# A change to a kernel

A Trainium2 kernel in raw Bass. Each change is traced through the code before it is run; then its result is given, and at the end why.

## The inputs

From the reference program:

~~~python
kernel_name = 'mk_sandwich_d1_jaxref_r8_6d38cf'
~~~

The reference program's inputs, by name, type and shape:

~~~text
L0_attn_x: float32 [4, 1024, 256]
L0_attn_wq: float32 [256, 2048]
L0_attn_wk: float32 [256, 512]
L0_attn_wv: float32 [256, 64]
L0_attn_wo: float32 [256, 256]
L0_ffn_w_up_q: int32 [1024, 256]
L0_ffn_w_up_scale: float32 [1024, 4]
L0_ffn_b_up: float32 [1024]
L0_ffn_w_up_lora_a: float32 [256, 16]
L0_ffn_w_up_lora_b: float32 [16, 1024]
L0_ffn_w_down_q: int32 [256, 1024]
L0_ffn_w_down_scale: float32 [256, 16]
L0_ffn_b_down: float32 [256]
L0_ffn_w_down_lora_a: float32 [1024, 16]
L0_ffn_w_down_lora_b: float32 [16, 256]
~~~

## The kernel

This version passes the check below. Parts that the changes do not touch are left out, as marked.

~~~python
from contextlib import ExitStack
import numpy as np
import concourse.bass as bass
from concourse import mybir
F32 = mybir.dt.float32
F32R = mybir.dt.float32r
F16 = mybir.dt.float16
BF16 = mybir.dt.bfloat16
I32 = mybir.dt.int32
ALU = mybir.AluOpType
ACT = mybir.ActivationFunctionType
AX_X = mybir.AxisListType.X
P = 128
B, S, D = 4, 1024, 256
NH, NG, DQK, DV = 16, 4, 128, 16
REP = NH // NG
WIN, FRONT = 64, 32
HID, RANK = 1024, 16
QBLK = 64
THETA = 10000.0
EPS = 1e-5
CH = 512
NC = B * S // CH
HALVES = S // CH
KC = D // P
HC = HID // P
BLK = CH // WIN
KEYS = 2 * WIN + FRONT
SLOTS = NG * BLK // 2
VP = 3 * (DV + 1)
PSCALE = 2.0 ** 14
MASKED = -1e30
ROPES = NG * (REP + 1)
ROPE_ORDER = ([("k", 0)] + [("q", 0, h) for h in range(REP)] + [("k", 1), ("k", 2)]
              + [("q", g, h) for g in (1, 2) for h in range(REP)] + [("k", 3)]
              + [("q", 3, h) for h in range(REP)])
ROPE_AT = {tile: n for n, tile in enumerate(ROPE_ORDER)}
PER_CHUNK = {"rope": ROPES, "vt": 1, "vw": 1, "vf": 1, "ot": 2, "wo": 2, "xa": 2, "up": 8,
             "down": 2, "xn": 2, "wt": 3, "wu": 4, "wd": 4}
def rope(*tile):
    return ("rope", ROPE_AT[tile])
NOW, NEXT, LAST, SETUP = 0, 1, -1, "setup"
JOBS = {
    0: [(NOW, rope("q", 1, 0)), (NOW, rope("q", 1, 1))],
    1: [(NOW, ("vw", 0)), (NOW, ("vf", 0)), (NOW, rope("q", 1, 2))],
    2: [(NOW, rope("q", 1, 3))],
    3: [(LAST, ("ot", 0)), (LAST, ("ot", 1))],
    4: [(LAST, ("wo", 0)), (LAST, ("wo", 1)), (NOW, rope("q", 2, 0))],
    5: [(NOW, rope("q", 2, 1)), (NOW, rope("q", 2, 2))],
    6: [(NOW, rope("q", 2, 3)), (NOW, rope("k", 3))],
    7: [(LAST, ("xa", 0)), (LAST, ("xa", 1))],
    8: [(LAST, ("up", 0)), (NOW, rope("q", 3, 0)), (LAST, ("up", 1)), (NOW, rope("q", 3, 1))],
    9: [(LAST, ("up", 2)), (NOW, rope("q", 3, 2)), (LAST, ("up", 3)), (NOW, rope("q", 3, 3))],
    10: [(NEXT, ("xn", 0)), (NEXT, ("xn", 1)), (LAST, ("down", 0))],
    11: [(LAST, ("up", 4)), (LAST, ("up", 5)), (NEXT, rope("k", 0))],
    12: [(LAST, ("up", 6)), (LAST, ("up", 7)), (NEXT, rope("q", 0, 0))],
    13: [(NEXT, rope("q", 0, 1)), (NEXT, rope("q", 0, 2))],
    14: [(NEXT, rope("q", 0, 3)), (LAST, ("down", 1))],
    15: [(NEXT, ("vt", 0)), (NEXT, rope("k", 1)), (NEXT, rope("k", 2))],
}
SETUP_JOBS = {3: [("wt", 0), ("wt", 1), ("wt", 2)], 5: [("wu", 0)], 6: [("wu", 1)], 7: [("wu", 2)],
              8: [("wu", 3)], 10: [("wd", 0)], 11: [("wd", 1)], 12: [("wd", 2)], 13: [("wd", 3)]}
PROLOGUE = [(NEXT, ("xn", 0)), (NEXT, ("xn", 1)), (NEXT, rope("k", 0))] + [
    (NEXT, rope("q", 0, h)) for h in range(REP)] + [
    (NEXT, ("vt", 0)), (NEXT, rope("k", 1)), (NEXT, rope("k", 2))]
EPILOGUE = [(LAST, ("ot", 0)), (LAST, ("ot", 1)), (LAST, ("wo", 0)), (LAST, ("wo", 1)),
            (LAST, ("xa", 0)), (LAST, ("xa", 1))] + [(LAST, ("up", n)) for n in range(4)] + [
            (LAST, ("down", 0))] + [(LAST, ("up", n)) for n in range(4, 8)] + [(LAST, ("down", 1))]
FLUSH = (3, 7, 10, 15)
BANKS = 3
LN = 5
FIRST, MIDDLE, FINAL = "first", "middle", "final"
def jobs_of(body, slot):
    found = [j for j in JOBS[slot] if not (body == FIRST and j[0] == LAST)
             and not (body == FINAL and j[0] == NEXT)]
    if body == FIRST:
        found = [(SETUP, j) for j in SETUP_JOBS.get(slot, [])] + found
    return found
def plan_banks(jobs, before):
    n, plan = len(jobs), []
    held = dict(enumerate(before))
    for i, job in enumerate(jobs):
        bank = (i - n) % BANKS
        plan.append((job, bank, held.get(bank)))
        held[bank] = job
    return plan, [held[b] for b in range(BANKS)]
def older(jobs):
    return [(label if label == SETUP else label - 1, job) for label, job in jobs]
def build(nc, x, wq, wk, wv, wo, up_q, up_scale, b_up, up_a, up_b, down_q, down_scale, b_down,
          down_a, down_b, tables, mask01, mask2, ident32, ident16, out):
    ctx = ExitStack()
    with ctx:
        def sb(name, shape, dt=F32):
            return ctx.enter_context(nc.sbuf_tensor(name, shape, dt))
        def sem(name):
            return ctx.enter_context(nc.semaphore(name))
# ... lines 97 to 101 left out
        wdn_hl = [sb(f"wdn_{p}", [P, HC, D], F32R) for p in "hl"]
# ... lines 103 to 105 left out
        bdn = sb("bdn", [P, D])
# ... lines 107 to 111 left out
        xa = sb("xa", [P, 4, D])
# ... lines 113 to 118 left out
        vt = sb("vt", [4 * DV, WIN + CH])
# ... lines 120 to 132 left out
        x2_hl = [sb(f"x2_{p}", [P, HC, CH // 2], F32R) for p in "hl"]
# ... lines 134 to 136 left out
        yo = scratch[:, 2048:3072].rearrange("p (t d) -> p t d", t=4)
# ... lines 138 to 156 left out
        ring = [ctx.enter_context(nc.psum_tensor(f"ring{b}", [P, CH], F32)) for b in range(BANKS)]
        ps_s = ctx.enter_context(nc.psum_tensor("ps_s", [P, 2, 512], F32))
        ps_t = ctx.enter_context(nc.psum_tensor("ps_t", [P, 1024], F32))
        ps_v = ctx.enter_context(nc.psum_tensor("ps_v", [P, 512], F32))
        done = {k: sem(f"{k}_done") for k in PER_CHUNK}
        high = {k: sem(f"{k}_high") for k in ("xn", "ot", "xa", "wu", "wd", "vw", "vf")}
        taken = {k: sem(f"{k}_taken") for k in PER_CHUNK}
# ... lines 164 to 180 left out
        ln_step = [sem(f"ln{i}_steps") for i in range(4)]
# ... lines 182 to 186 left out
        x2l_done = sem("hidden_low_done")
        y_norm = sem("network_normalised")
        x1_free = sem("x1_free")
        stored = [sem(f"stored{i}") for i in range(2)]
# ... lines 191 to 203 left out
        WSEQ = ["wk", "wq0", "wv", "wq1", "wq2", "wq3", "wo"]
        x_v = x.rearrange("b (c t p) d -> (b c) p t d", p=P, t=4)
        out_v = out.rearrange("b (c f t p) d -> (b c) f p t d", p=P, f=2, t=2)
        def count(c, label, kind, n):
            if label == SETUP:
                return n + 1
            per = PER_CHUNK[kind]
            return c * per + (label * per + n + 1)
        def half_of(c, label):
            return (c + label) % HALVES
        def sets(c, n):
            return c * SLOTS + (n + 1)
        def over_chunks(e, body_of):
            body_of(0, FIRST)
            with e.Fori(1, NC - 1) as c:
                body_of(c, MIDDLE)
            body_of(NC - 1, FINAL)
        def planned(body):
            jobs = [j for n in range(SLOTS) for j in jobs_of(body, n)]
            plan, tail = plan_banks(jobs, older(PROLOGUE[-BANKS:]))
            by_slot, at = [], 0
            for n in range(SLOTS):
                k = len(jobs_of(body, n))
                by_slot.append(plan[at:at + k])
                at += k
            return by_slot, tail
# ... lines 230 to 232 left out
        def held(e, q, value):
            e.wait_ge(q, value)
            e.sem_inc(gates[e.engine], 1)
# ... lines 236 to 238 left out
            def load_x(c, waited):
                if waited:
                    sp.wait_ge(done["xn"], count(c, NOW, "xn", 1))
                    sp.dma_start(xa[:, :, :], x_v[bass.ds(c + 1, 1)].rearrange("a p t d -> p (a t) d")).then_inc(ld_x, 16)
                else:
                    sp.dma_start(xa[:, :, :], x_v[0]).then_inc(ld_x, 16)
            def load_tables(c, label):
                src = tables[bass.ds(half_of(c, label), 1)] if not isinstance(c, int) else \
                    tables[half_of(c, label):half_of(c, label) + 1]
                sp.dma_start(cs[:, :, :], src.rearrange("a p t n -> p (a t) n")).then_inc(ld_cs, 16)
            def load_masks(c, label):
                src = mask01[bass.ds(half_of(c, label), 1)] if not isinstance(c, int) else \
                    mask01[half_of(c, label):half_of(c, label) + 1]
                sp.dma_start(m01[:, :, :], src.rearrange("a p t n -> p (a t) n")).then_inc(ld_m, 16)
            def load_wq(g):
                if g >= 2:
                    sp.wait_ge(w_lo, WSEQ.index(f"wq{g - 2}") + 1)
                sp.dma_start(wq_st[:, g % 2, :, :],
                             wq.rearrange("(k p) n -> p k n", p=P)[:, :, g * 512:(g + 1) * 512]
                             ).then_inc(ld_w[f"wq{g}"], 16)
            def store(c, f):
                sp.wait_ge(x1_free, c * 2 + (f - 2 + 2))
                at = out_v[bass.ds(c - 1, 1), f].rearrange("a p t d -> p (a t) d")
                sp.dma_start(at, yo[:, 2 * f:2 * f + 2, :]).then_inc(stored[f], 16)
# ... lines 263 to 287 left out
            def setup_loads_late():
                sp.wait_ge(w_lo, len(WSEQ))
                sp.dma_start(deq.bitcast(I32).rearrange("p (k n) -> p k n", k=HC),
                             up_q.rearrange("(k p) n -> p k n", p=P)).then_inc(ld_w["upq"], 16)
                sp.wait_ge(padded, 1)
                sp.dma_start(upb_st[0:RANK, :], up_b).then_inc(ld_w["rank"], 16)
                sp.dma_start(dnb_st[0:RANK, :], down_b).then_inc(ld_w["rank"], 16)
            def setup_loads_last():
                sp.wait_ge(done["wu"], 4)
                sp.dma_start(deq.bitcast(I32).rearrange("p (k n) -> p k n", k=KC),
                             down_q.rearrange("(k p) n -> p k n", p=P)).then_inc(ld_w["downq"], 16)
            def body_of(c, body):
                if body != FINAL:
                    load_x(c, True)
                if body == FIRST:
                    setup_loads_late()
                    setup_loads_last()
                else:
                    sp.wait_ge(x1_free, c * 2 - 1)
                    sp.dma_start(x1, x_v[bass.ds(c - 1, 1)].rearrange("a p t d -> p (a t) d")
                                 ).then_inc(ld_x1, 16)
                if body != FINAL:
                    sp.wait_ge(taken["rope"], count(c, NOW, "rope", ROPES - 1))
                    sp.wait_ge(sin_done, count(c, NOW, "rope", ROPES - 1))
                    load_tables(c, NEXT)
                if body != FIRST:
                    store(c, 0)
                if body != FINAL:
                    sp.wait_ge(s_done, sets(c, SLOTS - 4))
                    load_masks(c, NEXT)
                if body != FIRST:
                    store(c, 1)
# ... lines 320 to 328 left out
        def _(pe):
            PASSES = ((0, 0), (0, 1), (1, 0))
            def claim(c, before):
                if before is not None:
                    label, (kind, n) = before
                    held(pe, taken[kind], count(c, label, kind, n))
# ... lines 335 to 354 left out
            def transposes(c, m, body):
                pe.wait_ge(exp_done, sets(c, m))
                if body != FIRST or m:
                    pe.wait_ge(pl_done, sets(c, m - 1))
                for k in range(4):
                    pe.transpose(ps_t[:, k * P:(k + 1) * P], prob[:, k, 0:P], id32[:, :])
                pe.wait_ge(pf_done, sets(c, m))
                pe.transpose(ps_t[:, 4 * P:5 * P], pfront[:, :], id32[:, :]).then_inc(t_done, 1)
# ... lines 363 to 384 left out
            def three_passes(to, terms, start=True):
                for i, (a, b) in enumerate(terms):
                    for j, (pa, pb) in enumerate(PASSES):
                        mm = pe.matmul(to, a[pa], b[pb], start=start and i == 0 and j == 0,
                                       stop=i == len(terms) - 1 and j == len(PASSES) - 1)
                return mm
            def job(c, plan):
# ... lines 392 to 429 left out
                elif kind == "wo":
                    if n == 0:
                        pe.wait_ge(taken["ot"], count(c, label, "ot", 1))
                    for i in range(2):
                        t = 2 * n + i
# ... lines 435 to 441 left out
                elif kind == "up":
                    if n == 0:
                        pe.wait_ge(taken["xa"], count(c, label, "xa", 1))
                    f, h0 = n // 4, 2 * (n % 4)
                    for i in range(2):
                        at = (h0 + i) * P
                        mm = three_passes(to[:, i * 256:(i + 1) * 256],
                                          [([w[:, k, at:at + P] for w in wup_hl],
                                            [o[:, k, f * 256:(f + 1) * 256] for o in ot_hl]) for k in range(KC)])
                elif kind == "down":
                    pe.wait_ge(x2l_done, count(c, label, "up", 4 * n + 3))
                    for i in range(2):
                        mm = three_passes(to[:, i * D:(i + 1) * D],
                                          [([o[:, k, i * P:(i + 1) * P] for o in x2_hl], [w[:, k, :] for w in wdn_hl])
                                           for k in range(HC)])
                elif kind == "wt":
                    pe.wait_ge(ld_w["small"], 96)
                    blocks = [upa_st[:, k, :] for k in range(KC)] if n == 0 else \
                        [dna_st[:, 4 * (n - 1) + k, :] for k in range(4)]
                    for i, a in enumerate(blocks):
                        mm = pe.transpose(to[0:RANK, i * P:(i + 1) * P], a, id32[:, :])
                elif kind == "wu":
                    if n == 0:
                        pe.wait_ge(taken["wt"], 3)
                        pe.wait_ge(ld_w["rank"], 32)
                        pe.wait_ge(deq_done, 1)
# ... lines 468 to 474 left out
                elif kind == "wd":
                    if n == 0:
                        pe.wait_ge(deq_done, 2)
                    for i in range(2):
# ... lines 479 to 481 left out
                        for o in range(KC):
                            t = deq.rearrange("p (k n) -> p k n", k=KC)[:, o, h * P:(h + 1) * P]
                            mm = pe.matmul(to[:, i * D + o * P:i * D + (o + 1) * P], t, id32[:, :],
                                           start=False, stop=True, skip_group_check=True)
                mm.then_inc(done[kind], 1)
            def body_of(c, body):
                slots, _ = planned(body)
                for n in range(SLOTS):
                    scores(c, n, body)
                    if body != FIRST or n >= 1:
                        transposes(c, n - 1, body)
                    if n == 1 and body != FIRST:
                        values(c, n - 2, body)
                    for plan in slots[n]:
                        job(c, plan)
                    if n >= 2 or (n == 0 and body != FIRST):
                        values(c, n - 2, body)
# ... lines 499 to 506 left out
        def hi_lo(kind, n, bank):
            to = ring[bank][:, :]
            if kind == "xn":
                return [t[:, n, :] for t in xt_hl], to
            if kind == "xa":
                return [t[:, n, :] for t in ot_hl], to
            if kind == "ot":
                return [t[:, :, n * 256:(n + 1) * 256].rearrange("p h (b q) -> p b h q", q=WIN) for t in ot_hl], \
                    to.rearrange("p (b h q) -> p b h q", b=4, h=2)
            if kind == "wu":
                return [t[:, n // 2, (n % 2) * 512:(n % 2 + 1) * 512] for t in wup_hl], to
            return [t[:, 2 * n:2 * n + 2, :] for t in wdn_hl], to.rearrange("p (k n) -> p k n", k=2)
# ... lines 519 to 532 left out
        def _(act):
            def exp(c, n):
                act.wait_ge(max_done, sets(c, n))
                if not (isinstance(c, int) and c == 0 and n == 0):
                    act.wait_ge(t_done, sets(c, n - 1))
                for k in range(4):
                    e = nc.scalar.activation(prob[:, k, :],
                                             ps_s[:, k // 2, (k % 2) * KEYS:(k % 2 + 1) * KEYS],
                                             ACT.Exp, bias=nmax[:, n % 2, k:k + 1])
                e.then_inc(exp_done, 1)
            def prob_high(c, m):
                act.wait_ge(t_done, sets(c, m))
                nc.scalar.activation(p_hl[0][:, m % 2, :], ps_t[:, 0:5 * P], ACT.Copy, scale=PSCALE
                                     ).then_inc(ph_done, 1)
            def split_weight(name):
                i = WSEQ.index(name)
                act.wait_ge(ld_w[name], 32 if name == "wo" else 16)
                for src, parts in weight(name):
                    e = nc.scalar.activation(parts[0], src, ACT.Copy)
                e.then_inc(w_hi, 1)
            def item(c, plan):
                (label, (kind, n)), bank, _ = plan
                ps = ring[bank]
                act.wait_ge(done[kind], count(c, label, kind, n))
                if kind == "rope":
                    if not (isinstance(c, int) and c + label == 0 and n < 2):
                        act.wait_ge(rot_done, count(c, label, kind, n - 2))
                    nc.scalar.activation(turned[0:64, n % 2, :], ps[64:128, :], ACT.Copy)
                    nc.scalar.activation(turned[64:128, n % 2, :], ps[0:64, :], ACT.Copy).then_inc(swapped, 1)
                elif kind == "vt":
                    if isinstance(c, int) and c < 0:
                        act.wait_ge(zeroed, 1)
                    else:
                        nc.scalar.activation(vt[:, 0:WIN], vt[:, CH:CH + WIN], ACT.Copy).then_inc(v_carry, 1)
                        act.wait_ge(v_carry, c + (label + 0))
                    nc.scalar.activation(vtf[:, :].rearrange("p (k n) -> p k n", k=4),
                                         ps[0:64, 0:FRONT].unsqueeze(1).broadcast_to([64, 4, FRONT]), ACT.Copy)
                    nc.scalar.activation(vt[:, WIN:], ps[0:64, :], ACT.Copy).then_inc(taken["vt"], 1)
                elif kind == "vw":
                    nc.scalar.activation(vwin[:, :, :, 0:DV], ps[:, :].rearrange("p (w g d) -> p w g d", g=NG, d=DV),
                                         ACT.Copy).then_inc(high["vw"], 1)
                elif kind == "vf":
                    nc.scalar.activation(vfp[:, 0, :], ps[:, 0:64], ACT.Copy).then_inc(high["vf"], 1)
                elif kind == "wo":
                    act.wait_ge(ln_step[1], count(c, label, "wo", n) * LN)
                    for i in range(2):
                        t = 2 * n + i
                        e = nc.scalar.activation(zn[:, t, :], ps[:, i * D:(i + 1) * D], ACT.Identity,
                                                 bias=nmr[:, 1, t:t + 1], scale=rstd[:, 1, t:t + 1])
                    e.then_inc(taken["wo"], 1)
                elif kind == "up":
                    if n >= 2:
                        act.wait_ge(x2l_done, count(c, label, kind, n - 2))
                    for i in range(2):
                        h = 2 * (n % 4) + i
                        e = nc.scalar.activation(x2f[:, n % 2, i * 256:(i + 1) * 256], ps[:, i * 256:(i + 1) * 256],
                                                 ACT.Relu, bias=bup[:, h:h + 1])
                    e.then_inc(taken["up"], 1)
                elif kind == "wt":
                    act.wait_ge(padded, 1)
                    if n == 0:
                        nc.scalar.activation(upa_t[0:RANK, :], ps[0:RANK, 0:256], ACT.Copy).then_inc(taken["wt"], 1)
                    else:
                        nc.scalar.activation(dna_t[0:RANK, (n - 1) * 512:n * 512], ps[0:RANK, :], ACT.Copy
                                             ).then_inc(taken["wt"], 1)
                else:
                    parts, src = hi_lo(kind, n, bank)
                    nc.scalar.activation(parts[0], src, ACT.Copy).then_inc(high[kind], 1)
            def normalise_y(c, label, n):
                act.wait_ge(ln_step[3], count(c, label, "down", n) * LN)
                for i in range(2):
                    t = 2 * n + i
                    e = nc.scalar.activation(yo[:, t, :], yo[:, t, :], ACT.Identity,
                                             bias=nmr[:, 3, t:t + 1], scale=rstd[:, 3, t:t + 1])
                e.then_inc(y_norm, 1)
            def body_of(c, body):
                slots, _ = planned(body)
                for n in range(SLOTS):
                    exp(c, n)
                    if body != FIRST or n:
                        prob_high(c, n - 1)
                    if n:
                        for (label, (kind, k)), _, _ in slots[n - 1]:
                            if kind == "down":
                                normalise_y(c, label, k)
                    for plan in slots[n]:
                        if plan[0][1][0] != "down":
                            item(c, plan)
            act.wait_ge(ld_w["small"], 96)
            for name in ("wk", "wq0", "wv"):
                split_weight(name)
            for plan in prologue:
                item(-1, plan)
            for name in WSEQ[3:]:
                split_weight(name)
            over_chunks(act, body_of)
            prob_high(NC - 1, SLOTS - 1)
            for plan in epilogue:
                if plan[0][1][0] == "down":
                    normalise_y(NC, LAST, plan[0][1][1])
                else:
                    item(NC, plan)
        @block.vector
        def _(dve):
            V = nc.vector
            def maxima(c, n):
                dve.wait_ge(s_done, sets(c, n))
                V.tensor_reduce(nmax[:, n % 2, :].rearrange("p (b r) -> p b r", b=2),
                                ps_s[:, :, 0:2 * KEYS].rearrange("p b (r k) -> p b r k", r=2),
                                AX_X, ALU.max, negate=True).then_inc(max_done, 1)
            def prob_low(c, m):
                dve.wait_ge(ph_done, sets(c, m))
                V.scalar_tensor_tensor(p_hl[1][:, m % 2, :], ps_t[:, 0:5 * P], PSCALE, p_hl[0][:, m % 2, :],
                                       ALU.mult, ALU.subtract).then_inc(pl_done, 1)
            def sum_parts(c, m, body):
                m = m % SLOTS if m >= 0 else m
                g, s = divmod(m % SLOTS, NG)
                dve.wait_ge(pv_done, sets(c, m))
                if s == 0 and not (body == FIRST and m == 0):
                    dve.wait_ge(o_done, c * NG + (m // NG))
                V.tensor_reduce(osum[:, s, :, :], ps_v[:, 0:4 * VP].rearrange("p (k a n) -> p k n a", k=4, a=3),
                                AX_X, ALU.add).then_inc(os_done, 1)
                if s < NG - 1:
                    return
                dve.wait_ge(os_done, sets(c, m))
                all16 = osum[:, :, :, :].rearrange("p s k n -> p (s k) n")
                V.reciprocal(rsum[:, :].unsqueeze(2), all16[:, :, DV:DV + 1]).then_inc(r_done, 1)
                dve.wait_ge(r_done, c * NG + (m // NG + 1))
                if g == 0 and body != FIRST:
                    dve.wait_ge(done["ot"], count(c, LAST, "ot", 1))
                V.tensor_tensor(oall[:, :, g * 32:(g + 1) * 32].rearrange("p b (r d) -> p b r d", r=2),
                                all16[:, :, 0:DV].rearrange("p (b r) d -> p b r d", r=2),
                                rsum[:, :].rearrange("p (b r) -> p b r", r=2).unsqueeze(3).broadcast_to([P, BLK, 2, DV]),
                                ALU.mult).then_inc(o_done, 1)
            def ln_stats(i, srcs, t0, before):
                q, n = ln_step[i], len(srcs)
                for t, src in enumerate(srcs):
                    e = V.bn_stats(st[:, i, t0 + t, :], src)
                e.then_inc(q, 1)
                held(dve, q, before + 1)
                for t in range(n):
                    e = V.bn_aggr(mv[:, i, t0 + t, :], st[:, i, t0 + t, :])
                e.then_inc(q, 1)
                dve.wait_ge(q, before + 2)
                V.tensor_scalar(vareps[:, i, t0:t0 + n].unsqueeze(2), mv[:, i, t0:t0 + n, 1:2], EPS, None,
                                ALU.add).then_inc(q, 1)
                dve.wait_ge(q, before + 4)
                V.scalar_tensor_tensor(nmr[:, i, t0:t0 + n].unsqueeze(2), mv[:, i, t0:t0 + n, 0:1], -1.0,
                                       rstd[:, i, t0:t0 + n].unsqueeze(2), ALU.mult, ALU.mult).then_inc(q, 1)
            def norm_x(c, label):
                dve.wait_ge(ld_x, c * 16 + 16 * (label + 1))
                ln_stats(0, [xa[:, t, :] for t in range(4)], 0, c * LN + LN * label)
                dve.wait_ge(ln_step[0], c * LN + LN * (label + 1))
                for t in range(4):
                    e = V.tensor_scalar(xa[:, t, :], xa[:, t, :], rstd[:, 0, t:t + 1], nmr[:, 0, t:t + 1],
                                        ALU.mult, ALU.add)
                e.then_inc(xn_done, 1)
            def norm_x1(c, f):
                label = LAST
                dve.wait_ge(x1_done, c * 2 + (2 * label + f + 1))
                before = c * (2 * LN) + (2 * label + f) * LN
                ln_stats(2, [x1[:, 2 * f + i, :] for i in range(2)], 2 * f, before)
                dve.wait_ge(ln_step[2], before + LN)
                for i in range(2):
                    t = 2 * f + i
                    e = V.tensor_scalar(zn[:, t, :], x1[:, t, :], rstd[:, 2, t:t + 1], nmr[:, 2, t:t + 1],
                                        ALU.mult, ALU.add)
                e.then_inc(x1n_done, 1)
            def split_weight(name):
                i = WSEQ.index(name)
                dve.wait_ge(w_hi, i + 1)
                for src, parts in weight(name):
                    e = V.tensor_tensor(parts[1], src, parts[0], ALU.subtract)
                e.then_inc(w_lo, 1)
            def dequant(n):
                q, w = (up_q, down_q)[n], deq.bitcast(I32)
                dve.wait_ge(ld_w[("upq", "downq")[n]], 16)
                dve.wait_ge(ld_w["small"], 96)
                tiles, sc = ((HC, scu), (KC, scd))[n]
                wide = 2048 // tiles
                for k in range(tiles):
                    v = w[:, k * wide:(k + 1) * wide].rearrange("p (b n) -> p b n", n=QBLK)
                    o = deq[:, k * wide:(k + 1) * wide].rearrange("p (b n) -> p b n", n=QBLK)
                    e = V.scalar_tensor_tensor(o, v, -7.5, sc[:, k, :].unsqueeze(2).broadcast_to([P, wide // QBLK, QBLK]),
                                               ALU.add, ALU.mult)
                e.then_inc(deq_done, 1)
            def cosines(c, label, n, bank):
                dve.wait_ge(swapped, count(c, label, "rope", n))
                if n == 0:
                    dve.wait_ge(ld_cs, c * 16 + 16 * (label + 1))
                if not (isinstance(c, int) and c + label == 0 and n < 2):
                    dve.wait_ge(rot_done, count(c, label, "rope", n - 2))
                V.tensor_tensor(straight[:, n % 2, :], ring[bank][:, :], cs[:, 0, :], ALU.mult
                                ).then_inc(taken["rope"], 1)
# ... lines 727 to 765 left out
            def item(c, plan):
                (label, (kind, n)), bank, _ = plan
                ps = ring[bank]
                if kind == "rope":
                    cosines(c, label, n, bank)
                elif kind in ("xn", "ot", "xa", "wu", "wd"):
                    dve.wait_ge(high[kind], count(c, label, kind, n))
                    parts, src = hi_lo(kind, n, bank)
                    V.tensor_tensor(parts[1], src, parts[0], ALU.subtract).then_inc(taken[kind], 1)
                elif kind == "vw":
                    b = c * 7
                    dve.wait_ge(high["vw"], count(c, label, kind, n))
                    if not (isinstance(c, int) and c == 0):
                        dve.wait_ge(v_step, b)
                    else:
                        dve.wait_ge(zeroed, 1)
                    rest = vrest.rearrange("p (w g d) -> p w g d", g=NG, d=DV)
                    part = [vwin[:, :, :, i * (DV + 1):i * (DV + 1) + DV] for i in range(3)]
                    V.tensor_tensor(rest, ps[:, :].rearrange("p (w g d) -> p w g d", g=NG, d=DV), part[0],
                                    ALU.subtract).then_inc(taken["vw"], 1)
                    dve.wait_ge(taken["vw"], count(c, label, kind, n))
                    V.tensor_copy(part[1], rest).then_inc(v_step, 1)
                    dve.wait_ge(v_step, b + 1)
                    V.tensor_tensor(part[2], rest, part[1], ALU.subtract).then_inc(v_step, 1)
                elif kind == "vf":
                    b = c * 7
                    dve.wait_ge(high["vf"], count(c, label, kind, n))
                    V.tensor_tensor(vfrest[:, :], ps[:, 0:64], vfp[:, 0, :], ALU.subtract).then_inc(taken["vf"], 1)
                    dve.wait_ge(taken["vf"], count(c, label, kind, n))
                    V.tensor_copy(vfp[:, 1, :], vfrest[:, :]).then_inc(v_step, 1)
                    dve.wait_ge(v_step, b + 3)
                    V.tensor_tensor(vfp[:, 2, :], vfrest[:, :], vfp[:, 1, :], ALU.subtract).then_inc(v_step, 1)
                    dve.wait_ge(v_step, b + 4)
                    half = half_of(c, label)
                    for t in range(4):
                        rows = slice(32 * t, 32 * t + 32)
                        if isinstance(c, int):
                            to = vdiag[rows, half, :, t * VP:(t + 1) * VP]
                        else:
                            to = vdiag[rows, bass.ds(half, 1), :, t * VP:(t + 1) * VP].rearrange("p a g n -> p (a g) n")
                        e = V.tensor_scalar(to.rearrange("p g (a n) -> p g a n", a=3)[:, :, :, 0:DV],
                                            vfp[rows, :, :].rearrange("p a (g d) -> p g a d", g=NG), 1.0, None, ALU.mult)
                    e.then_inc(v_step, 3)
                elif kind == "wo":
                    dve.wait_ge(done["wo"], count(c, label, kind, n))
                    ln_stats(1, [ps[:, i * D:(i + 1) * D] for i in range(2)], 2 * n, count(c, label, kind, n - 1) * LN)
                elif kind == "up":
                    dve.wait_ge(taken["up"], count(c, label, kind, n))
                    V.tensor_copy(x2_hl[0][:, 2 * (n % 4):2 * (n % 4) + 2, :],
                                  x2f[:, n % 2, :].rearrange("p (k n) -> p k n", k=2)).then_inc(x2h_done, 1)
                elif kind == "down":
                    dve.wait_ge(done["down"], count(c, label, kind, n))
                    dve.wait_ge(stored[n], c * 16 + (16 * label + 16))
                    V.tensor_tensor(yo[:, 2 * n:2 * n + 2, :], ps[:, :].rearrange("p (k n) -> p k n", k=2),
                                    bdn[:, :].unsqueeze(1).broadcast_to([P, 2, D]), ALU.add).then_inc(taken["down"], 1)
                    dve.wait_ge(taken["down"], count(c, label, kind, n))
                    ln_stats(3, [yo[:, 2 * n + i, :] for i in range(2)], 2 * n, count(c, label, kind, n - 1) * LN)
            waiting = []
            def flush(c):
                if waiting:
                    rotate(c, *waiting.pop())
            def items(c, plans):
                for plan in plans:
                    label, (kind, n) = plan[0]
                    item(c, plan)
                    if kind == "rope":
                        flush(c)
                        waiting.append((label, n))
            def body_of(c, body):
                waiting[:] = [(NOW, ROPE_AT[("k", 2)])]
                slots, _ = planned(body)
                for n in range(SLOTS):
                    maxima(c, n)
                    if body != FIRST or n:
                        prob_low(c, n - 1)
                    if n in FLUSH:
                        flush(c)
                    if n == 5 and body != FINAL:
                        norm_x(c, NEXT)
                    if n == 6 and body != FIRST:
                        norm_x1(c, 0)
                        norm_x1(c, 1)
                    if body == FIRST and n == 4:
                        dequant(0)
                    if body == FIRST and n == 9:
                        dequant(1)
                    if body != FIRST and n == 1:
                        sum_parts(c, n - 2, body)
                    items(c, slots[n])
                    if n >= 2 or (n == 0 and body != FIRST):
                        sum_parts(c, n - 2, body)
                if body == FIRST:
                    dve.wait_ge(done["wd"], 4)
                    dve.sem_inc(x1_free, 1)
            V.memset(vwin[:, :, :, :], 0.0).then_inc(fill_step, 1)
            dve.wait_ge(fill_step, 1)
            V.memset(vwin[:, :, :, DV:DV + 1], 1.0)
            V.memset(minus_half[:, :], -0.5)
            V.memset(vdiag[:, :, :, :], 0.0)
            V.memset(vt[:, 0:WIN], 0.0).then_inc(fill_step, 1)
            dve.wait_ge(fill_step, 2)
            for t in range(4):
# ... lines 868 to 870 left out
            for name in ("wk", "wq0", "wv"):
                split_weight(name)
            items(-1, prologue)
            for name in WSEQ[3:]:
                split_weight(name)
            over_chunks(dve, body_of)
            prob_low(NC - 1, SLOTS - 1)
            sum_parts(NC - 1, SLOTS - 2, FINAL)
            sum_parts(NC - 1, SLOTS - 1, FINAL)
            for plan in epilogue:
                item(NC, plan)
                if plan[0][1] == ("wo", 1):
                    norm_x1(NC, 0)
                    norm_x1(NC, 1)
        @block.gpsimd
        def _(pool):
            G = nc.gpsimd
            def item(c, plan):
                label, (kind, n) = plan[0]
                if kind == "rope":
                    pool.wait_ge(swapped, count(c, label, "rope", n))
                    if n == 0:
                        pool.wait_ge(ld_cs, c * 16 + 16 * (label + 1))
                    G.tensor_tensor(turned[:, n % 2, :], turned[:, n % 2, :], cs[:, 1, :], ALU.mult
                                    ).then_inc(sin_done, 1)
                elif kind == "up":
                    pool.wait_ge(x2h_done, count(c, label, kind, n))
                    k = 2 * (n % 4)
                    G.tensor_tensor(x2_hl[1][:, k:k + 2, :], x2f[:, n % 2, :].rearrange("p (k n) -> p k n", k=2),
                                    x2_hl[0][:, k:k + 2, :], ALU.subtract).then_inc(x2l_done, 1)
                elif kind == "down":
                    power(3, 2 * n, 2, count(c, label, kind, n - 1) * LN)
                elif kind == "wo":
                    power(1, 2 * n, 2, count(c, label, kind, n - 1) * LN)
                    if n == 0:
                        pool.wait_ge(ld_x1, c * 16 + 16 * (label + 1))
                    pool.wait_ge(taken["wo"], count(c, label, kind, n))
                    G.tensor_tensor(x1[:, 2 * n:2 * n + 2, :], x1[:, 2 * n:2 * n + 2, :], zn[:, 2 * n:2 * n + 2, :],
                                    ALU.add).then_inc(x1_done, 1)
            def power(i, t0, n, before):
                pool.wait_ge(ln_step[i], before + 3)
                G.tensor_tensor(rstd[:, i, t0:t0 + n], vareps[:, i, t0:t0 + n], minus_half[:, 0:n], ALU.pow
                                ).then_inc(ln_step[i], 1)
            def power_x(c, label):
                power(0, 0, 4, c * LN + LN * label)
            def power_x1(c):
                for f in range(2):
                    power(2, 2 * f, 2, c * (2 * LN) + (2 * LAST + f) * LN)
            def gather_front(c, n):
                pool.wait_ge(exp_done, sets(c, n))
                if not (isinstance(c, int) and c == 0 and n == 0):
                    pool.wait_ge(t_done, sets(c, n - 1))
                pool.sem_inc(gates[pool.engine], 1)
                G.tensor_copy(pfront[:, :].rearrange("p (k n) -> p k n", k=4), prob[:, :, P:KEYS]
                              ).then_inc(pf_done, 1)
            def finish(c, label, n):
                pool.wait_ge(y_norm, count(c, label, "down", n))
                G.tensor_tensor(yo[:, 2 * n:2 * n + 2, :], yo[:, 2 * n:2 * n + 2, :], x1[:, 2 * n:2 * n + 2, :],
                                ALU.add).then_inc(x1_free, 1)
            def body_of(c, body):
                slots, _ = planned(body)
                for n in range(SLOTS):
                    gather_front(c, n)
                    if body == FIRST and n == 2:
                        pool.wait_ge(w_lo, len(WSEQ))
                        pool.wait_ge(v_step, 3)
                        G.memset(scratch[:, 2048:4608], 0.0).then_inc(padded, 1)
                    if n:
                        for (label, (kind, k)), _, _ in slots[n - 1]:
                            if kind == "down":
                                finish(c, label, k)
                    if n == 5 and body != FINAL:
                        power_x(c, NEXT)
                    if n == 6 and body != FIRST:
                        power_x1(c)
                    for plan in slots[n]:
                        item(c, plan)
            pool.wait_ge(zeroed, 1)
            power_x(-1, NEXT)
            for plan in prologue:
                item(-1, plan)
            over_chunks(pool, body_of)
            for plan in epilogue:
                item(NC, plan)
                if plan[0][1] == ("wo", 1):
                    power_x1(NC)
                if plan[0][1][0] == "down":
                    finish(NC, LAST, plan[0][1][1])
def constants():
    freq = (1.0 / THETA ** (np.arange(0, DQK, 2)[:DQK // 2].astype(np.float32) / DQK)).astype(np.float32)
    ang = np.outer(np.arange(S, dtype=np.float32), freq).T
    scale = np.float32(float(DQK) ** -0.25)
    cos, sin = np.cos(ang) * scale, np.sin(ang) * scale
    tables = np.stack([np.concatenate([cos, cos]), np.concatenate([-sin, sin])], 1)
    tables = tables.reshape(P, 2, HALVES, CH).transpose(2, 0, 1, 3)
    q = np.arange(P) % WIN
    half_masks = []
    for blk in range(3):
        row = WIN * blk + q[:, None]
        band_keys = WIN * (blk - 1) + np.arange(2 * WIN)[None, :]
        band = (band_keys >= 0) & (band_keys <= row) & (band_keys > row - WIN)
        front_keys = np.arange(FRONT)[None, :]
        front = front_keys <= row - WIN
        ok = np.concatenate([band, front], 1)
        half_masks.append(np.tile(np.where(ok, 0.0, MASKED), (1, 2)))
    mask01 = np.stack([np.stack([half_masks[0], half_masks[1]], 1), np.stack([half_masks[2]] * 2, 1)])
    return (np.ascontiguousarray(tables, dtype=np.float32), mask01, half_masks[2], np.eye(P))
_INS = ["L0_attn_x", "L0_attn_wq", "L0_attn_wk", "L0_attn_wv", "L0_attn_wo", "L0_ffn_w_up_q",
        "L0_ffn_w_up_scale", "L0_ffn_b_up", "L0_ffn_w_up_lora_a", "L0_ffn_w_up_lora_b", "L0_ffn_w_down_q",
        "L0_ffn_w_down_scale", "L0_ffn_b_down", "L0_ffn_w_down_lora_a", "L0_ffn_w_down_lora_b"]
def kernel(**inputs):
# ... lines 982 to 989 left out
    args = [nc.dram_tensor(f"in_{k}", a.shape, mybir.dt.from_np(a.dtype), kind="ExternalInput").ap()
            for k, a in arrays.items()]
    out = nc.dram_tensor("out", (B, S, D), F32, kind="ExternalOutput").ap()
# ... lines 993 to 996 left out
~~~

## The check

Each version is built for the chip and then run in the instruction-level simulator with its race detector on. The run must end, and the outputs must be finite and agree with the reference within bounds. A version can fail by a data race, a semaphore race, a deadlock, NaN or inf, wrong values, a read of memory that it has not written, or a refusal by the build. The simulator fills memory that was never written with NaN and refuses most reads of bytes that still belong to an earlier tile. The race detector takes semaphore waits and drains, with what follows from them, as order. Queue order serves between TensorE's matmuls and transposes, except in the row-tile case below; on another engine it does not order a compute instruction's write after an earlier compute instruction's read, whatever the distance. It also counts as data races, when nothing orders them, two engines on one PSUM bank and 32-partition quadrant, reads included; two matmuls from different row tiles of one tiling mode into one bank and quadrant; and two Pool instructions in which different Q7 cores both read or both write the same 16 partitions, the cores being counted from each operand's start partition. A wait on an engine's compute instruction covers its earlier compute instructions. Most reads of SBUF or PSUM bytes last written under another tensor's name are refused, padding included.

## Change 1, to the kernel above

~~~diff
--- before.py
+++ after.py
@@ -31,42 +31,39 @@
 PSCALE = 2.0 ** 14
 MASKED = -1e30
 ROPES = NG * (REP + 1)
-ROPE_ORDER = ([("k", 0)] + [("q", 0, h) for h in range(REP)] + [("k", 1), ("k", 2)]
-              + [("q", g, h) for g in (1, 2) for h in range(REP)] + [("k", 3)]
-              + [("q", 3, h) for h in range(REP)])
+ROPE_ORDER = ([("k", 0)] + [("q", 0, h) for h in range(REP)] + [("k", 1)] + [("q", 1, h) for h in range(REP)]
+              + [("k", 2)] + [("q", 2, h) for h in range(REP)] + [("k", 3)] + [("q", 3, h) for h in range(REP)])
 ROPE_AT = {tile: n for n, tile in enumerate(ROPE_ORDER)}
 PER_CHUNK = {"rope": ROPES, "vt": 1, "vw": 1, "vf": 1, "ot": 2, "wo": 2, "xa": 2, "up": 8,
-             "down": 2, "xn": 2, "wt": 3, "wu": 4, "wd": 4}
+             "down": 4, "xn": 2, "wt": 3, "wu": 4, "wd": 4}
 def rope(*tile):
     return ("rope", ROPE_AT[tile])
 NOW, NEXT, LAST, SETUP = 0, 1, -1, "setup"
 JOBS = {
     0: [(NOW, rope("q", 1, 0)), (NOW, rope("q", 1, 1))],
     1: [(NOW, ("vw", 0)), (NOW, ("vf", 0)), (NOW, rope("q", 1, 2))],
-    2: [(NOW, rope("q", 1, 3))],
-    3: [(LAST, ("ot", 0)), (LAST, ("ot", 1))],
-    4: [(LAST, ("wo", 0)), (LAST, ("wo", 1)), (NOW, rope("q", 2, 0))],
-    5: [(NOW, rope("q", 2, 1)), (NOW, rope("q", 2, 2))],
-    6: [(NOW, rope("q", 2, 3)), (NOW, rope("k", 3))],
-    7: [(LAST, ("xa", 0)), (LAST, ("xa", 1))],
-    8: [(LAST, ("up", 0)), (NOW, rope("q", 3, 0)), (LAST, ("up", 1)), (NOW, rope("q", 3, 1))],
-    9: [(LAST, ("up", 2)), (NOW, rope("q", 3, 2)), (LAST, ("up", 3)), (NOW, rope("q", 3, 3))],
-    10: [(NEXT, ("xn", 0)), (NEXT, ("xn", 1)), (LAST, ("down", 0))],
-    11: [(LAST, ("up", 4)), (LAST, ("up", 5)), (NEXT, rope("k", 0))],
-    12: [(LAST, ("up", 6)), (LAST, ("up", 7)), (NEXT, rope("q", 0, 0))],
-    13: [(NEXT, rope("q", 0, 1)), (NEXT, rope("q", 0, 2))],
-    14: [(NEXT, rope("q", 0, 3)), (LAST, ("down", 1))],
-    15: [(NEXT, ("vt", 0)), (NEXT, rope("k", 1)), (NEXT, rope("k", 2))],
+    2: [(NOW, rope("q", 1, 3)), (LAST, ("ot", 0)), (LAST, ("ot", 1))],
+    3: [(LAST, ("wo", 0)), (LAST, ("wo", 1)), (NOW, rope("k", 2))],
+    4: [(NOW, rope("q", 2, 0)), (NOW, rope("q", 2, 1))],
+    5: [(NOW, rope("q", 2, 2)), (LAST, ("xa", 0)), (LAST, ("xa", 1)), (NOW, rope("q", 2, 3))],
+    6: [(LAST, ("up", 0)), (LAST, ("up", 1)), (NOW, rope("k", 3))],
+    7: [(LAST, ("up", 2)), (LAST, ("up", 3))],
+    8: [(NOW, rope("q", 3, 0)), (NOW, rope("q", 3, 1)), (NOW, rope("q", 3, 2))],
+    9: [(NOW, rope("q", 3, 3)), (LAST, ("down", 0))],
+    10: [(NEXT, ("xn", 0)), (NEXT, ("xn", 1)), (LAST, ("down", 1))],
+    11: [(NEXT, rope("k", 0)), (LAST, ("up", 4)), (LAST, ("up", 5))],
+    12: [(NEXT, rope("q", 0, 0)), (LAST, ("up", 6)), (LAST, ("up", 7))],
+    13: [(NEXT, rope("q", 0, 1)), (LAST, ("down", 2))],
+    14: [(NEXT, rope("q", 0, 2)), (LAST, ("down", 3))],
+    15: [(NEXT, rope("q", 0, 3)), (NEXT, ("vt", 0)), (NEXT, rope("k", 1))],
 }
 SETUP_JOBS = {3: [("wt", 0), ("wt", 1), ("wt", 2)], 5: [("wu", 0)], 6: [("wu", 1)], 7: [("wu", 2)],
               8: [("wu", 3)], 10: [("wd", 0)], 11: [("wd", 1)], 12: [("wd", 2)], 13: [("wd", 3)]}
 PROLOGUE = [(NEXT, ("xn", 0)), (NEXT, ("xn", 1)), (NEXT, rope("k", 0))] + [
-    (NEXT, rope("q", 0, h)) for h in range(REP)] + [
-    (NEXT, ("vt", 0)), (NEXT, rope("k", 1)), (NEXT, rope("k", 2))]
-EPILOGUE = [(LAST, ("ot", 0)), (LAST, ("ot", 1)), (LAST, ("wo", 0)), (LAST, ("wo", 1)),
-            (LAST, ("xa", 0)), (LAST, ("xa", 1))] + [(LAST, ("up", n)) for n in range(4)] + [
-            (LAST, ("down", 0))] + [(LAST, ("up", n)) for n in range(4, 8)] + [(LAST, ("down", 1))]
-FLUSH = (3, 7, 10, 15)
+    (NEXT, rope("q", 0, h)) for h in range(REP)] + [(NEXT, ("vt", 0)), (NEXT, rope("k", 1))]
+EPILOGUE = [(LAST, (kind, n)) for kind, n in [("ot", 0), ("ot", 1), ("wo", 0), ("wo", 1), ("xa", 0), ("xa", 1)]
+            + [("up", n) for n in range(4)] + [("down", 0), ("down", 1)]
+            + [("up", n) for n in range(4, 8)] + [("down", 2), ("down", 3)]]
 BANKS = 3
 LN = 5
 FIRST, MIDDLE, FINAL = "first", "middle", "final"
@@ -449,11 +446,10 @@
                                           [([w[:, k, at:at + P] for w in wup_hl],
                                             [o[:, k, f * 256:(f + 1) * 256] for o in ot_hl]) for k in range(KC)])
                 elif kind == "down":
-                    pe.wait_ge(x2l_done, count(c, label, "up", 4 * n + 3))
-                    for i in range(2):
-                        mm = three_passes(to[:, i * D:(i + 1) * D],
-                                          [([o[:, k, i * P:(i + 1) * P] for o in x2_hl], [w[:, k, :] for w in wdn_hl])
-                                           for k in range(HC)])
+                    pe.wait_ge(x2l_done, count(c, label, "up", 4 * (n // 2) + 3))
+                    i = n % 2
+                    mm = three_passes(to[:, 0:D], [([o[:, k, i * P:(i + 1) * P] for o in x2_hl],
+                                                    [w[:, k, :] for w in wdn_hl]) for k in range(HC)])
                 elif kind == "wt":
                     pe.wait_ge(ld_w["small"], 96)
                     blocks = [upa_st[:, k, :] for k in range(KC)] if n == 0 else \
@@ -599,7 +595,7 @@
                     parts, src = hi_lo(kind, n, bank)
                     nc.scalar.activation(parts[0], src, ACT.Copy).then_inc(high[kind], 1)
             def normalise_y(c, label, n):
-                act.wait_ge(ln_step[3], count(c, label, "down", n) * LN)
+                act.wait_ge(ln_step[3], c * (2 * LN) + (2 * label + n + 1) * LN)
                 for i in range(2):
                     t = 2 * n + i
                     e = nc.scalar.activation(yo[:, t, :], yo[:, t, :], ACT.Identity,
@@ -613,8 +609,8 @@
                         prob_high(c, n - 1)
                     if n:
                         for (label, (kind, k)), _, _ in slots[n - 1]:
-                            if kind == "down":
-                                normalise_y(c, label, k)
+                            if kind == "down" and k % 2:
+                                normalise_y(c, label, k // 2)
                     for plan in slots[n]:
                         if plan[0][1][0] != "down":
                             item(c, plan)
@@ -628,10 +624,11 @@
             over_chunks(act, body_of)
             prob_high(NC - 1, SLOTS - 1)
             for plan in epilogue:
-                if plan[0][1][0] == "down":
-                    normalise_y(NC, LAST, plan[0][1][1])
-                else:
+                kind, n = plan[0][1]
+                if kind != "down":
                     item(NC, plan)
+                elif n % 2:
+                    normalise_y(NC, LAST, n // 2)
         @block.vector
         def _(dve):
             V = nc.vector
@@ -815,11 +812,13 @@
                                   x2f[:, n % 2, :].rearrange("p (k n) -> p k n", k=2)).then_inc(x2h_done, 1)
                 elif kind == "down":
                     dve.wait_ge(done["down"], count(c, label, kind, n))
-                    dve.wait_ge(stored[n], c * 16 + (16 * label + 16))
-                    V.tensor_tensor(yo[:, 2 * n:2 * n + 2, :], ps[:, :].rearrange("p (k n) -> p k n", k=2),
-                                    bdn[:, :].unsqueeze(1).broadcast_to([P, 2, D]), ALU.add).then_inc(taken["down"], 1)
-                    dve.wait_ge(taken["down"], count(c, label, kind, n))
-                    ln_stats(3, [yo[:, 2 * n + i, :] for i in range(2)], 2 * n, count(c, label, kind, n - 1) * LN)
+                    f, i = divmod(n, 2)
+                    if i == 0:
+                        dve.wait_ge(stored[f], c * 16 + (16 * label + 16))
+                    V.tensor_tensor(yo[:, n, :], ps[:, 0:D], bdn[:, :], ALU.add).then_inc(taken["down"], 1)
+                    if i == 1:
+                        dve.wait_ge(taken["down"], count(c, label, kind, n))
+                        ln_stats(3, [yo[:, 2 * f + i, :] for i in range(2)], 2 * f, c * (2 * LN) + (2 * label + f) * LN)
             waiting = []
             def flush(c):
                 if waiting:
@@ -832,28 +831,26 @@
                         flush(c)
                         waiting.append((label, n))
             def body_of(c, body):
-                waiting[:] = [(NOW, ROPE_AT[("k", 2)])]
+                waiting[:] = [(NOW, ROPE_AT[("k", 1)])]
                 slots, _ = planned(body)
                 for n in range(SLOTS):
                     maxima(c, n)
                     if body != FIRST or n:
                         prob_low(c, n - 1)
-                    if n in FLUSH:
-                        flush(c)
-                    if n == 5 and body != FINAL:
+                    if body != FIRST or n >= 3:
+                        sum_parts(c, n - 3, body)
+                    if n == 7 and body != FINAL:
                         norm_x(c, NEXT)
-                    if n == 6 and body != FIRST:
-                        norm_x1(c, 0)
-                        norm_x1(c, 1)
                     if body == FIRST and n == 4:
                         dequant(0)
                     if body == FIRST and n == 9:
                         dequant(1)
-                    if body != FIRST and n == 1:
-                        sum_parts(c, n - 2, body)
+                    if n == 10 and body == FINAL:
+                        flush(c)
                     items(c, slots[n])
-                    if n >= 2 or (n == 0 and body != FIRST):
-                        sum_parts(c, n - 2, body)
+                    if n == 4 and body != FIRST:
+                        norm_x1(c, 0)
+                        norm_x1(c, 1)
                 if body == FIRST:
                     dve.wait_ge(done["wd"], 4)
                     dve.sem_inc(x1_free, 1)
@@ -874,6 +871,7 @@
             for name in WSEQ[3:]:
                 split_weight(name)
             over_chunks(dve, body_of)
+            sum_parts(NC - 1, SLOTS - 3, FINAL)
             prob_low(NC - 1, SLOTS - 1)
             sum_parts(NC - 1, SLOTS - 2, FINAL)
             sum_parts(NC - 1, SLOTS - 1, FINAL)
@@ -898,8 +896,8 @@
                     k = 2 * (n % 4)
                     G.tensor_tensor(x2_hl[1][:, k:k + 2, :], x2f[:, n % 2, :].rearrange("p (k n) -> p k n", k=2),
                                     x2_hl[0][:, k:k + 2, :], ALU.subtract).then_inc(x2l_done, 1)
-                elif kind == "down":
-                    power(3, 2 * n, 2, count(c, label, kind, n - 1) * LN)
+                elif kind == "down" and n % 2:
+                    power(3, n - 1, 2, c * (2 * LN) + (2 * label + n // 2) * LN)
                 elif kind == "wo":
                     power(1, 2 * n, 2, count(c, label, kind, n - 1) * LN)
                     if n == 0:
@@ -924,7 +922,7 @@
                 G.tensor_copy(pfront[:, :].rearrange("p (k n) -> p k n", k=4), prob[:, :, P:KEYS]
                               ).then_inc(pf_done, 1)
             def finish(c, label, n):
-                pool.wait_ge(y_norm, count(c, label, "down", n))
+                pool.wait_ge(y_norm, c * 2 + (2 * label + n + 1))
                 G.tensor_tensor(yo[:, 2 * n:2 * n + 2, :], yo[:, 2 * n:2 * n + 2, :], x1[:, 2 * n:2 * n + 2, :],
                                 ALU.add).then_inc(x1_free, 1)
             def body_of(c, body):
@@ -937,14 +935,14 @@
                         G.memset(scratch[:, 2048:4608], 0.0).then_inc(padded, 1)
                     if n:
                         for (label, (kind, k)), _, _ in slots[n - 1]:
-                            if kind == "down":
-                                finish(c, label, k)
-                    if n == 5 and body != FINAL:
+                            if kind == "down" and k % 2:
+                                finish(c, label, k // 2)
+                    if n == 7 and body != FINAL:
                         power_x(c, NEXT)
-                    if n == 6 and body != FIRST:
-                        power_x1(c)
                     for plan in slots[n]:
                         item(c, plan)
+                    if n == 4 and body != FIRST:
+                        power_x1(c)
             pool.wait_ge(zeroed, 1)
             power_x(-1, NEXT)
             for plan in prologue:
@@ -954,8 +952,9 @@
                 item(NC, plan)
                 if plan[0][1] == ("wo", 1):
                     power_x1(NC)
-                if plan[0][1][0] == "down":
-                    finish(NC, LAST, plan[0][1][1])
+                kind, n = plan[0][1]
+                if kind == "down" and n % 2:
+                    finish(NC, LAST, n // 2)
 def constants():
     freq = (1.0 / THETA ** (np.arange(0, DQK, 2)[:DQK // 2].astype(np.float32) / DQK)).astype(np.float32)
     ang = np.outer(np.arange(S, dtype=np.float32), freq).T
~~~

### Trace

1. Hunks, in order.
- `ROPE_ORDER` becomes k0 q0 k1 q1 k2 q2 k3 q3.
- `PER_CHUNK["down"]` goes from 2 to 4.
- `JOBS`, `PROLOGUE` and `EPILOGUE` are reordered; k2 moves from NEXT to NOW at slot 3. `FLUSH` goes.
- PE `down` makes one 256-column half per job, in `to[:, 0:D]`.
- ACT `normalise_y`, Pool `power(3, …)` and `finish` run on odd `down` jobs only, with explicit counts on `ln_step[3]` and `y_norm`.
- DVE `down` writes one `yo[:, n, :]`, with statistics on odd n.
- DVE `body_of`: `waiting` starts at k1; `sum_parts(n-3)` replaces n-2; `norm_x` moves to slot 7; `norm_x1` moves to after slot 4's items; one flush at slot 10, in FINAL only.
- The tail gains `sum_parts(NC-1, SLOTS-3)`.
- Pool moves `power_x` and `power_x1` to match.

2. Ring banks across bodies. `bank = (i - n) % BANKS` puts the last three jobs in banks 0, 1, 2. A repeated body needs its last three jobs to match `older(PROLOGUE[-BANKS:])`. Slot 15 ends q(0,3), vt, k1, and the prologue also ends q(0,3), vt, k1. FIRST and MIDDLE both end that way, so each claim names the true previous user. FINAL passes its own tail to the epilogue.

3. Counts for `down`. `count(c, LAST, "down", n)` is 4c-4+n+1; c=1 gives 1 to 4, and four increments per chunk come from PE and DVE. Layer norm 3 uses `c * (2 * LN) + (2 * label + f) * LN`: c=1 gives 0 and 5, c=2 gives 10 and 15. `normalise_y` waits 5 and 10, matching five steps per half. Pool's odd job n=1 passes t0=0 and before=0; n=3 passes t0=2 and before=5. `finish` waits `y_norm` at 1, then 2, at c=1. Even `down` jobs fall through Pool's `item` without action. These counts agree.

4. Does `yo` lose an ordering? The even half waits `stored[f]` at 16c, the same value as before, and its odd sibling follows that wait on DVE. The statistics wait `taken["down"]` at the odd count, which covers the earlier half's write. Only `ps[:, 0:D]` is read, exactly the columns PE wrote, so no stale columns enter.

5. Could `up` 4 overwrite `x2_hl` while `down` 1 reads it? PE issues `down` 1 in slot 10 and `up` 4 in slot 11. ACT waits `done["up"]`, DVE's copy waits `taken["up"]`, and Pool waits `x2h_done`. The Trainium skill's TensorE page says matmuls start and complete in program order, so `up` 4's completion covers `down` 0 and 1. `up` 0 of the next chunk follows `down` 3 likewise. Both `down` 0 and 1 wait for `up` 3, and 2 and 3 for `up` 7, through `4 * (n // 2) + 3`.

6. Removed flushes: is every group rotated before its scores?
- q(1,3) in slot 2 is flushed by k2 in slot 3, before scores 4.
- q(2,3) in slot 5 is flushed by k3 in slot 6, before scores 8.
- q(3,3) in slot 9 is flushed by k0 NEXT in slot 11, before scores 12; FINAL has no k0 and flushes at slot 10.
- q(0,3) NEXT is flushed by k1 in slot 15, before the next slot 0.
- k1 is carried as `(NOW, k1)` and flushed by q(1,0) in slot 0; the reset replaces the NEXT label.

7. Does the k0 dependence close a cycle? `cosines` for k0 waits `ld_cs`. `load_tables` waits `taken["rope"]` and `sin_done` for q(3,3), both from slot 9, not its rotation. SP's earlier waits include `done["wu"]` at 4 (slot 8) in FIRST, or `x1_free` at 2c-1 later; both are met by then. k0's `rot_done` threshold is q(3,2), rotated when q(3,3) was processed. There is no cycle.

8. The lag-3 `sum_parts`. PE writes `ps_v` for set n-3 at the end of slot n-1, and DVE reads it early in slot n. PE's next `values(n-2)` ends slot n. At c=1, slot 0 sums -3, slot 1 sums -2 and slot 2 sums -1. PE computes -2 at the end of slot 0 and -1 in slot 1 before its jobs. The wait inside `values` is left out. If it awaits the previous sum, DVE supplies that before its items in the same slot. The tail sums 13, then runs `prob_low(15)`, then sums 14 and 15, so every set is summed once.

9. Is `oall` complete and protected? `ot` moves to slot 2; set -1 is summed in DVE slot 2 before items, needing only PE slot 1. `job`'s wait for `ot` is left out. Overwriting `oall` for g=0 happens at m=3, now slot 6, after `done["ot"]`; `o_done` at s=0 protects `osum` and `rsum`. For m=-1 the formula gives `r_done` at `c * NG`, the right total.

10. Moved norms. `wo` runs in slot 3. Pool waits `ld_x1` and `taken["wo"]`, then increments `x1_done`. DVE `norm_x1` follows slot 4's items and Pool's `power_x1` follows its own slot 4 items; those rope items need nothing from either. `xa` is in slot 5, afterwards. `norm_x` in slot 7 meets Pool's `power_x` in slot 7. Pool first needs `exp_done(7)` and `t_done(6)`, both obtainable after DVE's `maxima(7)`, which precedes `norm_x`. Slot 10's `xn` follows. Neither pair blocks.

11. `finish` and stores. `down` 1 in slot 10 gives `normalise_y` and `finish(0)` in slot 11; `down` 3 gives slot 15. `x1_free` still reaches 2c then 2c+1 in body c, so `store` and the following x1 load remain valid. ACT emits `prob_high(10)` before `normalise_y`, so DVE's `prob_low(10)` is not trapped behind it.

12. Late k2: are its sources alive? The NEXT `xn` jobs rewrite `xt_hl` in slot 10, after k2 (slot 3) and q(3,3) (slot 9) in PE order. `cs` is reloaded only after all NOW ropes. The k buffer's own waits sit in `rotate` and `scores`, left out. Printed `rope` counts go through `ROPE_AT`, except SP's two at `ROPES - 1`, which is still q(3,3), and k order stays 0, 1, 2, 3.

13. Setup jobs: `dequant(0)` in slot 4 precedes `wu` in slot 5, and `dequant(1)` in slot 9 precedes `wd` in slot 10. `upq` needs `w_lo` from before the body, and `downq` needs `wu` 3 from slot 8. Both close.

14. Weighing: no printed line yields a race, cycle or wrong count. The riskiest new access is the delayed `ps_v` read in `sum_parts(n-3)`. It is closed on the read side by `dve.wait_ge(pv_done, sets(c, m))`, with the writer's side unseen. The next risk is k2's hidden buffer waits. The forecast is a pass.

Verdict before the run: it passes the check (chance of passing: 82 in 100).

### Result

The version passed the check.

## Why change 1 passed

A near version deadlocked:

~~~text
DeadlockException: Deadlock detected!
simulate(): machine quiescent with 13 timeline(s) still parked — deadlock:
  The program has branches, so an instruction said to be still to come may never run.
  Core 0: PE is stuck at I-2646 (EventSemaphore, just before kernel.py:344): tiles_rotated (Sem135) is 159 and must be >= 160. Everything found on this core that adds to it has run; DVE I-5536 (TensorTensor, kernel.py:733) is the last in program order.
[cut]
~~~

From that version to this one:

~~~diff
--- before.py
+++ after.py
@@ -846,4 +846,6 @@
                     if body == FIRST and n == 9:
                         dequant(1)
+                    if n == 10 and body == FINAL:
+                        flush(c)
                     items(c, slots[n])
                     if n == 4 and body != FIRST:
~~~

The removal of `FLUSH` was the likeliest break. DVE rotates a rope tile only when the next rope item runs `flush(c)` after its `cosines`, so the last tile before a gap needs another trigger. FIRST and MIDDLE have one: k0 of the next chunk, in slot 11, rotates q(3,3), taken in slot 9. FINAL drops every NEXT job (`j[0] == NEXT`), so no later rope follows q(3,3) in that body. The added `if n == 10 and body == FINAL:` / `flush(c)` performs that rotation. In the kernel before change 1, slot 10 in `FLUSH` did so.

The near version differs only by lacking those two lines. Chunks number 8 and each has `ROPES` = 4 * 5 = 20 tiles, so 160 rotations are due. The message shows PE stuck with `tiles_rotated` at 159, needing 160, with everything found that adds to it already run: exactly one rotation missing. The stuck wait is likely in `scores` for slot 12, where group 3 starts; that code is left out. The deciding rule, that a wait cannot pass when no remaining instruction raises its semaphore, comes from the message. The pending-by-one scheme comes from the code.

The trace in hindsight. Step 6 decided it: it noted that "FINAL has no k0 and flushes at slot 10". Step 14 named `ps_v` as the riskiest access, whereas the near run shows that the last q(3,3) rotation was the edge; step 6 had already closed it. Steps 8, 9 and 12 leaned on the hidden waits in `values`, `job`, `rotate` and `scores`, and step 2 on the unprinted epilogue plan. The passing run settles those doubts for the simulator only; a chip run is not run.

To carry over. When fixed flushes of a one-behind queue are replaced by the next item's flush, check each body variant that omits later items, and confirm the last pending entry is still drained before its consumer's wait.
